# A change to a kernel

A Trainium2 kernel in raw Bass. Each change is traced through the code before it is run; then its result is given, and at the end why.

## The inputs

From the reference program:

~~~python
kernel_name = 'mk_rec_standalone_d1_rec_r8_0d486d'
~~~

The reference program's inputs, by name, type and shape:

~~~text
r_cont_features: float32 [1024, 20]
r_item_id: int32 [1024]
r_past_interactions: int32 [1024, 10]
r_price_rank: int32 [1024]
r_city: int32 [1024]
r_last_item: int32 [1024]
r_impression_index: int32 [1024]
r_past_interactions_sess: int32 [1024, 30]
r_past_actions_sess: int32 [1024, 30]
r_last_click_item: int32 [1024]
r_last_click_impression: int32 [1024]
r_last_interact_index: int32 [1024]
r_neighbor_prices: float32 [1024, 25]
r_city_platform: int32 [1024]
L0_rec_mask: bool [1024, 10]
L0_rec_emb_item: float32 [62500, 128]
L0_rec_emb_price: float32 [30, 128]
L0_rec_emb_city: float32 [6250, 128]
L0_rec_emb_imp: float32 [30, 128]
L0_rec_emb_act: float32 [10, 128]
L0_rec_emb_cp: float32 [7500, 128]
L0_rec_gru_wih0: float32 [2, 192, 256]
L0_rec_gru_whh0: float32 [2, 192, 64]
L0_rec_gru_bih0: float32 [2, 192]
L0_rec_gru_bhh0: float32 [2, 192]
L0_rec_gru_wih1: float32 [2, 192, 128]
L0_rec_gru_whh1: float32 [2, 192, 64]
L0_rec_gru_bih1: float32 [2, 192]
L0_rec_gru_bhh1: float32 [2, 192]
L0_rec_bn_g: float32 [1920]
L0_rec_bn_b: float32 [1920]
L0_rec_w1: float32 [1852, 1920]
L0_rec_b1: float32 [1852]
L0_rec_w2: float32 [256, 1920]
L0_rec_b2: float32 [256]
L0_rec_wout: float32 [256]
L0_rec_bout: float32 []
~~~

## The kernel

This version passes the check below. Parts that the changes do not touch are left out, as marked.

~~~python
from contextlib import ExitStack
import concourse.bass as bass
from concourse import mybir
ALU = mybir.AluOpType
ACT = mybir.ActivationFunctionType
F32 = mybir.dt.float32
F32R = mybir.dt.float32r
BF16 = mybir.dt.bfloat16
I32 = mybir.dt.int32
U32 = mybir.dt.uint32
P = 128
H = 64
T = 30
B = 1024
BT = B // P
C = 2
CW = B // C
PAIRS = T // 2
PEEL = 3
OWN = PAIRS - PEEL
NPAST = 10
STATS_END = T // 2 + 7
FT = 15
MT = 15
H1 = 1852
N2 = 256
EPS = 1e-5
V_ITEM, V_CITY, V_CP, V_PRICE, V_IMP, V_ACT = 62500, 6250, 7500, 30, 30, 10
SMALL = T + 4
G_ITEM, G_LAST, G_LCI, G_CITY, G_CP, G_POOL = range(6)
(X_PRICE, X_IMP, X_LCIMP, X_LII, X_ITEM, X_POOL, X_CITY, X_LAST, X_LCI, X_CP, X_INTER, X_ILAST, X_ILC, X_IMPL,
 X_SESS) = range(FT)
REFERENCE_TILES = (X_ITEM, X_POOL, X_PRICE, X_CITY, X_LAST, X_IMP, X_INTER, X_ILAST, X_SESS, X_LCI, X_LCIMP,
                   X_LII, X_ILC, X_IMPL, X_CP)
NS = 4
FD = FT - NS
NG = FT - 1
EARLY = 8
ROWS = 96
V_SMALL = 30
R_SECOND, R_CONT, R_CONT2, R_SUM2, R_NEIGH, R_SQ = 0, 1, 32, 64, 65, 96
N_CONT, N_NEIGH = 20, 25
def rec_kernel(nc, d, out):
    xT_dram = nc.dram_tensor("session_x_T", (T, P, B), F32, kind="Internal").ap()
    h0_dram = nc.dram_tensor("layer0_h_T", (T, P, B), F32, kind="Internal").ap()
    small_dram = nc.dram_tensor("small_ids", (SMALL, B), BF16, kind="Internal").ap()
    ctx = ExitStack()
    with ctx:
        def sb(name, shape, dt=F32):
            return ctx.enter_context(nc.sbuf_tensor(name, shape, dt))
        def sem(name):
            return ctx.enter_context(nc.semaphore(name))
        ident = sb("ident", [P, P])
        ones = sb("ones", [P, 1])
# ... lines 55 to 69 left out
        emb_n = sb("emb_n", [P, NS, V_SMALL])
# ... lines 71 to 76 left out
        prime = sb("prime", [1, 16])
        NCOL = T + NPAST + 5
# ... lines 79 to 81 left out
        other = sb("other", [P, B])
# ... lines 83 to 86 left out
        tmp = sb("tmp", [P, FT])
# ... lines 88 to 92 left out
        with nc.sbuf_tensor("XH", [P, FT, B], F32) as XH:
# ... lines 94 to 96 left out
        with ExitStack() as gru:
            def gb(name, shape, dt=F32):
                return gru.enter_context(nc.sbuf_tensor(name, shape, dt))
# ... lines 100 to 106 left out
            E = gb("E", [P, 6, BT, P])
# ... lines 108 to 110 left out
        y_lo = sb("y_lo", [P, B], F32R)
        w2_hi = sb("w2_hi", [P, N2], F32R)
        w2_lo = sb("w2_lo", [P, N2], F32R)
        x_hi = sb("x_hi", [P, FD, B], F32R)
        w_hi = sb("w_hi", [P, 2, FD, P], F32R)
        w_lo = sb("w_lo", [P, 2, FD, P], F32R)
        tab = sb("tab", [ROWS, 2, NS * P], BF16)
        tab_mid = sb("tab_mid", [V_SMALL, NS * P], BF16)
        sb("space", [P, 3 * P * 2])
        feat_oh = sb("feat_oh", [ROWS, NS, B], BF16)
        tab_rest = sb("tab_rest", [V_SMALL, 2, NS * P])
        xs = work[:, 0:4 * B].rearrange("p (par f b) -> p par f b", par=2, f=2)
        xe = work[:, 4 * B:8 * B].rearrange("p (par f b) -> p par f b", par=2, f=2)
        ring = work[:, 8 * B:12 * B].rearrange("p (par f t e) -> p par f t e", par=2, f=2, t=BT)
        gate_tiles = ([XH[:, k, :] for k in (9, 10, 11, 12)], [xe[:, k // 2, k % 2, :] for k in range(4)])
        r, z, n, zc = ([tiles[k].rearrange("p (c b) -> p c b", c=C) for tiles in gate_tiles] for k in range(4))
# ... lines 127 to 136 left out
        part = XH[0:V_ACT, 5, 0:3 * 6 * H // 2].bitcast(BF16).rearrange("p (k n) -> p k n", k=3)
        emb_rest = XH[0:30, 9, 0:2 * 2 * P].rearrange("p (k e n) -> p k e n", k=2, e=2)
        emb_part = XH[0:30, 10, 0:3 * P].bitcast(BF16).rearrange("p (k e n) -> p k e n", k=3, e=2)
        feat_rows = XH[0:ROWS, 4:6, :].rearrange("p a b -> p (a b)").bitcast(BF16).rearrange("p (k b) -> p k b", k=4)
        sum2 = h1[0:1, 0, :]
        h2 = h1
        y = other[0:1, :]
        ps = ctx.enter_context(nc.psum_tensor("ps", [P, 8, CW], F32))
        ps_r, ps_z, ps_xn = ps[:, 0:2, :], ps[:, 2:4, :], ps[:, 4:6, :]
        ps_t = ps[:, 7, :]
        def ps_hn(c, own):
            return ps[:, 6 + c * own, :]
        s_pre_w = sem("weights_loaded")
# ... lines 150 to 159 left out
        s_fpool = sem("past_column_pooled")
# ... lines 161 to 173 left out
        s_hhi, s_hlo, s_wsp = sem("h_high_part"), sem("h_low_part"), sem("recurrent_weights_split")
        s_max = sem("session_max")
        s_ft, s_fe = sem("feature_product"), [sem("feature_evacuated_by_act"), sem("feature_evacuated_by_dve")]
        s_frow = sem("feature_rows_loaded")
        s_foh = sem("feature_onehots")
        s_fx = sem("feature_norm_steps")
        s_stat = sem("feature_statistics")
        s_feat = sem("all_features_but_session")
        s_pw = sem("pool_feature_step")
        s_acc = sem("row_sums_accumulated")
        s_rows = sem("row_sums")
        s_sum = sem("sum_rows_placed")
        s_plo = sem("early_features_split")
        s_oth = sem("other_rows")
        s_c2 = sem("cont_squared")
        s_sqrt = sem("deviation")
# ... lines 190 to 196 left out
        s_embn = sem("small_tables_normalised")
        s_tp = sem("table_product")
        s_tab = sem("table_parts")
# ... lines 200 to 212 left out
        N_W = 20
        L1N = 2 * T
        def col(j):
            return ids_ok[:, j * BT:(j + 1) * BT]
        block = ctx.enter_context(nc.Block())
        @block.sync
        def _(sp):
# ... lines 220 to 222 left out
            for dst, src in ((ident[:], d["ident"]), (cmp_act[:], d["cmp_act"]), (cmp_emb[:], d["cmp_emb"]),
# ... lines 224 to 227 left out
                             (bn1[:], d["bn1"]), (bn2[:], d["bn2"]), (b1[:], d["b1"]), (b2[:], d["b2"])):
                sp.dma_start(dst, src).then_inc(s_pre_w, 16)
            sp.wait_ge(s_dve, 1)
            for l in range(2):
# ... lines 232 to 241 left out
            def load_x(S, par):
                sp.dma_start(xs[:, par, 0, :], xT_dram[S]).then_inc(s_xs[par], 16)
                sp.dma_start(xs[:, par, 1, :], xT_dram[T - 1 - S]).then_inc(s_xs[par], 16)
            def load_actions(S, par):
                sp.dma_start(act_rows[0:32, par, :], small_dram[S].partition_broadcast(32)).then_inc(s_ar[par], 16)
                sp.dma_start(act_rows[32:64, par, :], small_dram[T - 1 - S].partition_broadcast(32)).then_inc(s_ar[par], 16)
            def load1(S, par):
                sp.dma_start(xs[:, par, 0, :], h0_dram[S]).then_inc(s_xs[par], 16)
                sp.dma_start(xs[:, par, 1, :], h0_dram[T - 1 - S]).then_inc(s_xs[par], 16)
            def store_h(S):
                for c in range(C):
                    sp.wait_ge(s_h, 2 * S + c + 3)
                    sp.dma_start(h0_dram[S, 0:H, c * CW:(c + 1) * CW], h[0:H, c, :]).then_inc(s_hs[c], 16)
                    sp.dma_start(h0_dram[T - 1 - S, H:P, c * CW:(c + 1) * CW], h[H:P, c, :]).then_inc(s_hs[c], 16)
# ... lines 256 to 259 left out
            with sp.Fori(0, (T // 2 - PEEL) // 2) as i:
                for u in range(2):
                    S = i * 2 + u
# ... lines 263 to 283 left out
            with sp.Fori((T // 2 - PEEL) // 2, T // 2 - 1) as i:
                for u in range(2):
                    S = i * 2 + u
# ... lines 287 to 302 left out
            with sp.Fori(0, T // 2 - 1) as i:
                for u in range(2):
                    S = i * 2 + u
# ... lines 306 to 325 left out
        def _(pool):
            pool.wait_ge(s_idok, 3)
            def gather(dst, idx, table, done):
                pool.indirect_dma_start(dst, None, table,
                                        bass.IndirectOffsetOnAxis(ap=idx.bitcast(U32), axis=0)).then_inc(done, 16)
            def gather_pair(j, par, first=False):
                nc.gpsimd.tensor_copy(ids_now[:, par, :], ids_ok[:, bass.ds(j * (2 * BT), 2 * BT)]).then_inc(s_now, 1)
                pool.wait_ge(s_now, j + 1)
                pool.sem_inc(s_tick_pool, 1)
                for f in range(2):
                    for b in range(BT):
                        gather(ring[:, par, f, b, :], ids_now[:, par, f * BT + b:f * BT + b + 1], d["emb_item"],
                               s_gath[par])
# ... lines 339 to 350 left out
            def past_column(k):
                pool.wait_ge(s_fpool, k)
                nc.gpsimd.tensor_copy(ids_now[:, 1, 0:BT], ids_ok[:, bass.ds((k + T) * BT, BT)]).then_inc(s_fnow, 1)
                pool.wait_ge(s_fnow, k)
                pool.sem_inc(s_tick_pool, 1)
                for b in range(BT):
                    gather(ring[:, 0, 0, b, :], ids_now[:, 1, b:b + 1], d["emb_item"], s_fring)
# ... lines 358 to 365 left out
            G = nc.gpsimd
            steps = [0]
            def link(ins):
                ins.then_inc(s_pw, 1)
                steps[0] += 1
                pool.wait_ge(s_pw, steps[0])
# ... lines 372 to 399 left out
        def _(pe):
# ... lines 401 to 404 left out
            def transpose_quarter(q, par, w_gath, w_ev):
                if q == 0:
                    pe.wait_ge(s_gath[par], w_gath)
                pe.wait_ge(s_ev, w_ev)
                f, half = q // 2, q % 2
                for k in range(4):
                    last = nc.tensor.transpose(ps_t[:, k * P:(k + 1) * P], ring[:, par, f, 4 * half + k, :], ident[:])
                last.then_inc(s_t, 1)
            def x_product(l, c, par, N):
                pe.wait_ge(s_zc, N + 1)
                pe.wait_ge(s_t2, N + 1)
                for g, bank in enumerate((ps_r, ps_z, ps_xn)):
                    for f in range(2):
                        last = nc.tensor.matmul(bank[f * H:(f + 1) * H, c, :], wx[l][:, f, g, :],
                                                xs[:, par, f, c * CW:(c + 1) * CW], start=True,
                                                stop=(l == 1 and g == 2), skip_group_check=True)
                if l == 0:
                    for g, bank in enumerate((ps_r, ps_z, ps_xn)):
                        last = nc.tensor.matmul(bank[:, c, :], act_tab[:, g, :],
                                                onehot[:, par, c * CW:(c + 1) * CW], start=False, stop=(g == 2),
                                                skip_group_check=True)
                last.then_inc(s_px, 1)
            def h_product(l, c, N, own):
                def part(w, rhs, g, bank, start=False, stop=False):
                    return nc.tensor.matmul(bank, w[:, l, g, :], rhs[:, c, :], start=start, stop=stop,
                                            skip_group_check=True)
                pe.wait_ge(s_hhi, N + 1 + 2 * l)
                for w in (wh_lo, wh_hi):
                    part(w, h_hi, 0, ps_r[:, c, :])
                if not own:
                    pe.wait_ge(s_t1, N + 1)
                part(wh_lo, h_hi, 2, ps_hn(c, own), start=True)
                part(wh_hi, h_hi, 2, ps_hn(c, own))
                pe.wait_ge(s_hlo, N + 1 + 2 * l)
                part(wh_hi, h_lo, 0, ps_r[:, c, :], stop=True).then_inc(s_pr, 1)
                part(wh_hi, h_lo, 2, ps_hn(c, own), stop=True).then_inc(s_phn, 1)
                for w in (wh_lo, wh_hi):
                    part(w, h_hi, 1, ps_z[:, c, :])
                part(wh_hi, h_lo, 1, ps_z[:, c, :], stop=True).then_inc(s_pz, 1)
            for j in range(PEEL):
                for q in range(4):
# ... lines 446 to 448 left out
            with pe.Fori(0, (T // 2 - PEEL) // 2) as i:
                for u in range(2):
                    S = i * 2 + u
# ... lines 452 to 463 left out
            pe.wait_ge(s_ev, 4 * PAIRS + 1)
            pe.wait_ge(s_t1, 2 * OWN + 1)
            with pe.Fori((T // 2 - PEEL) // 2, T // 2) as i:
                for u in range(2):
                    S = i * 2 + u
                    pe.wait_ge(s_xs[u], (i + 1) * 32)
                    pe.wait_ge(s_oh, S + 1)
                    for c in range(C):
                        x_product(0, c, u, S * 2 + c)
                        h_product(0, c, S * 2 + c, 1)
            pe.wait_ge(s_fgath, 16 * BT * 5)
            pe.wait_ge(s_fpool, NPAST)
            pe.wait_ge(s_foh, 1)
            pe.wait_ge(s_h, 2 * T + 2)
            for k, (slot, x) in enumerate(FEATURES):
                if k >= 4:
                    pe.wait_ge(s_fe[k % 2], (k - 4) // 2 + 1)
                for half in range(2):
                    bank = ps[:, 2 * (k % 4) + half, :]
                    if k < 6:
                        for q in range(4):
                            last = nc.tensor.transpose(bank[:, q * P:(q + 1) * P], E[:, slot, 4 * half + q, :], ident[:])
                    else:
                        last = nc.tensor.matmul(bank, emb_tab[:, slot, :], feat_oh[:, k - 6, half * CW:(half + 1) * CW],
# ... lines 488 to 491 left out
            with pe.Fori(T // 2, T) as i:
                for u in range(2):
                    S = i * 2 + u
                    pe.wait_ge(s_xs[u], (i + 1) * 32)
                    for c in range(C):
                        x_product(1, c, u, S * 2 + c)
                        h_product(1, c, S * 2 + c, 1)
            def table_product(par, w_w1, w_m1e):
                pe.wait_ge(s_w1[par], w_w1)
                pe.wait_ge(s_m1e, w_m1e)
                for t in range(NS):
                    last = nc.tensor.matmul(ps[0:V_SMALL, 4 + 2 * par, t * P:(t + 1) * P], emb_n[:, t, :],
                                            w1r[:, par, t, :], start=True, stop=True)
                last.then_inc(s_tp, 1)
            def feature_products(par, half, k):
                bank, cols = ps[:, 4 + 2 * par + half, :], slice(half * CW, (half + 1) * CW)
                for w, x in ((w_lo, x_hi), (w_hi, x_lo), (w_hi, x_hi)):
                    nc.tensor.matmul(bank, w[:, par, k, :], x[:, k, cols], start=(k == 0 and w is w_lo), stop=False,
                                     skip_group_check=True)
            def onehot_products(par, half):
                for t in range(NS):
                    last = nc.tensor.matmul(ps[:, 4 + 2 * par + half, :], tab[:, par, t * P:(t + 1) * P],
                                            feat_oh[:, t, half * CW:(half + 1) * CW], start=False, stop=(t == NS - 1),
                                            skip_group_check=True)
                last.then_inc(s_m1, 1)
            def dense1(m, par, w_w1, w_m1e):
                pe.wait_ge(s_lo, m + 1)
                pe.wait_ge(s_tab, 6 * m + 6)
                for half in range(2):
                    for k in range(FD):
                        feature_products(par, half, k)
                    onehot_products(par, half)
                    if half == 0:
                        table_product(1 - par, w_w1, w_m1e)
            def dense2(n, start=False, stop=False):
                pe.wait_ge(s_ylo, n + 1)
                for w, x in ((w2_lo, y_hi), (w2_hi, y_lo), (w2_hi, y_hi)):
                    for m2 in range(2):
                        for half in range(2):
                            last = nc.tensor.matmul(ps[:, 2 * m2 + half, :], w[:, m2 * P:(m2 + 1) * P],
                                                    x[:, half * CW:(half + 1) * CW], start=(start and w is w2_lo),
                                                    stop=(stop and w is w2_hi and x is y_hi), skip_group_check=True)
                last.then_inc(s_m2, 1)
            pe.wait_ge(s_embn, 1)
            pe.wait_ge(s_max, 2 * T + 2)
            table_product(0, 16, 2)
            table_product(1, 16, 2)
            pe.wait_ge(s_acc, 1)
            for k in range(2):
                for half in range(2):
                    last = nc.tensor.matmul(ps[0:1, 2 * k + half, :], ones[:], acc[:, k, half * CW:(half + 1) * CW],
                                            start=True, stop=True)
            last.then_inc(s_rows, 1)
            pe.wait_ge(s_lo, 1)
            for k in range(FD):
                if k < EARLY:
                    pe.wait_ge(s_plo, k + 1)
                else:
                    pe.wait_ge(s_app, k - EARLY + 1)
                for half in range(2):
                    if k == 0 and half == 0:
                        pe.wait_ge(s_tab, 6)
                    feature_products(0, half, k)
            for half in range(2):
                onehot_products(0, half)
            dense2(1, start=True)
            with pe.Fori(0, MT // 2) as i:
                for u in range(2):
                    m = i * 2 + u
                    dense1(m + 1, 1 - u, i * 16 + 32, m * 2 + 4)
# ... lines 562 to 570 left out
        def _(act):
            act.wait_ge(s_pre_w, 16 * N_W)
            act.wait_ge(s_dve, 5)
            def evacuate(j, q, par):
                act.wait_ge(s_t, j * 4 + q + 1)
                nc.scalar.activation(xe[:, par, q // 2, (q % 2) * CW:(q % 2 + 1) * CW], ps_t, ACT.Copy).then_inc(s_ev, 1)
            def store_pair(j, par):
                act.wait_ge(s_ev, j * 4 + 5)
                act.dma_start(xT_dram[j], xe[:, par, 0, :]).then_inc(s_xd[par], 16)
                act.dma_start(xT_dram[T - 1 - j], xe[:, par, 1, :]).then_inc(s_xd[par], 16)
            def gates(l, c, N):
                act.wait_ge(s_pr, N + 1)
                nc.scalar.activation(r[l][:, c, :], ps_r[:, c, :], ACT.Sigmoid, bias=brz[:, l, 0:1]).then_inc(s_r, 1)
                act.wait_ge(s_pz, N + 1)
                nc.scalar.activation(z[l][:, c, :], ps_z[:, c, :], ACT.Sigmoid, bias=brz[:, l, 1:2]).then_inc(s_z, 1)
                nc.scalar.activation(zc[l][:, c, :], ps_z[:, c, :], ACT.Sigmoid, bias=brz_neg[:, l, 1:2], scale=-1.0)\
                    .then_inc(s_zc, 1)
            def new(l, c, N):
                act.wait_ge(s_t2, N + 3)
                nc.scalar.activation(n[l][:, c, :], t_buf[:, c, :], ACT.Tanh, bias=bih[:, l, 2:3]).then_inc(s_n, 1)
            def high(l, c, N):
                act.wait_ge(s_h, N + 3 + 2 * l)
                nc.scalar.activation(h_hi[:, c, :], h[:, c, :], ACT.Copy).then_inc(s_hhi, 1)
            nc.scalar.activation(y[:, 0:1], ones[0:1, :], ACT.Sigmoid)
            for j in range(PEEL):
                if j >= 2:
                    act.wait_ge(s_xd[j % 2], 32 * (j // 2) + 1)
                for q in range(4):
                    evacuate(j, q, j % 2)
                store_pair(j, j % 2)
            with act.Fori(0, (T // 2 - PEEL) // 2) as i:
                for u in range(2):
                    S = i * 2 + u
# ... lines 604 to 615 left out
                    high(0, 1, S * 2 + 1)
            def chain_steps(l, first, end):
                with act.Fori(first, end) as i:
                    for u in range(2):
                        for c in range(C):
                            gates(l, c, i * 4 + 2 * u + c)
                            new(l, c, i * 4 + 2 * u + c)
                            high(l, c, i * 4 + 2 * u + c)
# ... lines 624 to 626 left out
                bk = 2 * (k % 4)
                nc.scalar.activation(XH[:, FEATURES[k][1], :], ps[:, bk:bk + 2, :].rearrange("p a b -> p (a b)"),
                                     ACT.Copy).then_inc(s_fe[0], 1)
            act.wait_ge(s_xd[0], 32 * 8 + 1)
            act.wait_ge(s_xd[1], 32 * 7 + 1)
            chain_steps(1, T // 2, STATS_END)
            act.wait_ge(s_oth, 80)
            nc.scalar.activation(other[R_CONT2:R_CONT2 + N_CONT, :], other[R_CONT2:R_CONT2 + N_CONT, :], ACT.Square)\
                .then_inc(s_c2, 1)
            act.wait_ge(s_fx, 2)
            nc.scalar.activation(tmp[:, 0:NG], tmp[:, 0:NG], ACT.Sqrt).then_inc(s_sqrt, 1)
            chain_steps(1, STATS_END, T)
            act.wait_ge(s_max, 2 * T + 2)
            def split_hi(m, par, w_w1, w_m1):
                act.wait_ge(s_w1[par], w_w1)
                if w_m1 is not None:
                    act.wait_ge(s_m1, w_m1)
                nc.scalar.activation(w_hi[:, par], w1r[:, par, NS:FT], ACT.Copy).then_inc(s_hi, 1)
            split_hi(0, 0, 16, None)
            act.wait_ge(s_plo, EARLY + 1)
            for k in range(EARLY, FD):
                if k == FD - 1:
                    act.wait_ge(s_fx, 9)
                    nc.scalar.activation(tmp[:, NG:FT], tmp[:, NG:FT], ACT.Sqrt).then_inc(s_sqrt, 1)
                    act.wait_ge(s_fx, 13)
                    nc.scalar.activation(XH[:, X_SESS, :], XH[:, X_SESS, :], ACT.Identity, bias=std[:, NG:FT],
                                         scale=ac[:, 0, NG:FT]).then_inc(s_nact, 1)
                    act.wait_ge(s_nact, 1)
                nc.scalar.activation(x_hi[:, k, :], XH[:, NS + k, :], ACT.Copy).then_inc(s_xhi, 1)
            act.wait_ge(s_rows, 1)
            nc.scalar.activation(sum2, ps[0:1, 0:2, :].rearrange("p a b -> p (a b)"), ACT.Square).then_inc(s_sum, 1)
            nc.scalar.activation(other[R_SQ:R_SQ + 1, :], ps[0:1, 2:4, :].rearrange("p a b -> p (a b)"), ACT.Copy)\
                .then_inc(s_sum, 1)
            split_hi(1, 1, 16, None)
            def deviation(par, w_bn):
                act.wait_ge(s_bn, w_bn)
                nc.scalar.activation(fold2[:, par, 0:1], fold2[:, par, 0:1], ACT.Sqrt).then_inc(s_dev, 1)
            def second_high(n, src):
                act.wait_ge(s_norm, n)
                act.sem_inc(s_tick_act, 1)
                if not isinstance(n, int) or n > 1:
                    act.wait_ge(s_m2, n - 1)
                nc.scalar.activation(y_hi[:], src, ACT.Copy).then_inc(s_yhi, 1)
            def relu1(m, par):
                act.wait_ge(s_ylo, m + 1)
                for half in range(2):
                    act.wait_ge(s_m1, m * 2 + half + 1)
                    act.sem_inc(s_tick_act, 1)
                    nc.scalar.activation(h1[:, par, half * CW:(half + 1) * CW], ps[:, 4 + 2 * par + half, :], ACT.Relu,
                                         bias=b1[:, bass.ds(m, 1)]).then_inc(s_m1e, 1)
                deviation(par, m * 7 + 10)
# ... lines 678 to 696 left out
        def _(dve):
            V = nc.vector
# ... lines 699 to 710 left out
            V.memset(prime[:, 1:2], 0.0).then_inc(s_t1, 1)
            V.memset(prime[:, 2:3], 0.0).then_inc(s_ev, 1)
            for c in range(C):
                V.memset(prime[:, 6 + c:7 + c], 0.0).then_inc(s_hs[c], 1)
                V.memset(prime[:, 10 + c:11 + c], 0.0).then_inc(s_m1e, 1)
                V.memset(prime[:, 8 + c:9 + c], 0.0).then_inc(s_xd[c], 1)
            V.memset(prime[:, 5:6], 0.0).then_inc(s_fpool, 1)
            V.memset(prime[:, 3:4], 0.0).then_inc(s_px, 2)
            V.memset(prime[:, 13:14], 0.0).then_inc(s_ylo, 1)
            V.memset(XH[:, X_SESS, :], -3.0e38).then_inc(s_max, 2)
            dve.wait_ge(s_ids, 48)
# ... lines 722 to 743 left out
            dve.wait_ge(s_dve, 3)
            V.tensor_scalar(brz_neg[:], brz[:], -1.0, None, ALU.mult).then_inc(s_dve, 2)
            dve.wait_ge(s_tabps, 1)
            count = [5]
            def link(ins):
                ins.then_inc(s_dve, 1)
                count[0] += 1
                dve.wait_ge(s_dve, count[0])
            for parts, rest, src in ((part, part_rest, ps_hn(0, 0)[0:V_ACT, 0:384]), (emb_part, emb_rest, emb_s[:])):
# ... lines 753 to 756 left out
                link(V.tensor_copy(parts[:, 2], rest[:, 1]))
            V.memset(prime[:, 4:5], 0.0).then_inc(s_tabps, 1)
            def build_onehot(S, par, w_rows):
                dve.wait_ge(s_ar[par], w_rows)
                dve.wait_ge(s_px, S * 2)
                V.tensor_scalar(onehot[:, par, :], act_rows[:, par, :], cmp_act[:], None, ALU.is_equal).then_inc(s_oh, 1)
            def cell(l, c, N, w_store, own=1):
                dve.wait_ge(s_r, N + 1)
                dve.wait_ge(s_phn, N + 1)
                V.scalar_tensor_tensor(t_buf[:, c, :], ps_hn(c, own), bhh[:, l, 2:3], r[l][:, c, :], ALU.add, ALU.mult)\
                    .then_inc(s_t1, 1)
                dve.wait_ge(s_t1, N + 2)
                V.tensor_tensor(t_buf[:, c, :], t_buf[:, c, :], ps_xn[:, c, :], ALU.add).then_inc(s_t2, 1)
                dve.wait_ge(s_z, N + 1)
                V.tensor_tensor(zh[:, c, :], z[l][:, c, :], h[:, c, :], ALU.mult).then_inc(s_zh, 1)
                dve.wait_ge(s_zh, N + 1)
                dve.wait_ge(s_zc, N + 3)
                dve.wait_ge(s_n, N + 1)
                V.tensor_tensor(n[l][:, c, :], n[l][:, c, :], zc[l][:, c, :], ALU.mult).then_inc(s_m, 1)
                dve.wait_ge(s_m, N + 1)
                if w_store is not None:
                    dve.wait_ge(s_hs[c], w_store)
                V.tensor_tensor(h[:, c, :], n[l][:, c, :], zh[:, c, :], ALU.add).then_inc(s_h, 1)
            def low(l, c, N):
                dve.wait_ge(s_hhi, N + 3 + 2 * l)
                V.tensor_tensor(h_lo[:, c, :], h[:, c, :], h_hi[:, c, :], ALU.subtract).then_inc(s_hlo, 1)
            build_onehot(0, 0, 32)
            def past_max(k):
                dve.wait_ge(s_fring, (k + 1) * (16 * BT))
                dve.wait_ge(s_fpool, k)
                V.tensor_tensor(E[:, G_POOL], E[:, G_POOL], ring[:, 0, 0], ALU.max).then_inc(s_fpool, 1)
            with dve.Fori(0, OWN // 2) as i:
                for u in range(2):
                    S = i * 2 + u
                    cell(0, 0, S * 2, S * 32 + 1, 0)
                    build_onehot(S + 1, (u + 1) % 2, (i + (u + 1) // 2 + 1) * 32)
                    low(0, 0, S * 2)
                    cell(0, 1, S * 2 + 1, S * 32 + 1, 0)
                    low(0, 1, S * 2 + 1)
            with dve.Fori(OWN // 2, T // 2 - 1) as i:
                for u in range(2):
                    S = i * 2 + u
                    cell(0, 0, S * 2, S * 32 + 1)
                    build_onehot(S + 1, (u + 1) % 2, (i + (u + 1) // 2 + 1) * 32)
                    low(0, 0, S * 2)
                    cell(0, 1, S * 2 + 1, S * 32 + 1)
                    low(0, 1, S * 2 + 1)
                past_max(i - (T // 2 - NPAST))
            dve.wait_ge(s_frow, 64)
            dve.wait_ge(s_t, 4 * PAIRS)
            V.tensor_scalar(feat_oh[:, :, :], feat_rows[:, :, :], cmp_emb[:], None, ALU.is_equal).then_inc(s_foh, 1)
            cell(0, 0, 2 * (T - 2), 32 * (T - 2) + 1)
            build_onehot(T - 1, 1, 32 * (T // 2))
            low(0, 0, 2 * (T - 2))
            cell(0, 1, 2 * (T - 2) + 1, 32 * (T - 2) + 1)
            low(0, 1, 2 * (T - 2) + 1)
            for c in range(C):
                cell(0, c, 2 * (T - 1) + c, 32 * (T - 1) + 1)
                low(0, c, 2 * (T - 1) + c)
            past_max(NPAST - 1)
            for k in range(1, 10, 2):
                dve.wait_ge(s_ft, k + 1)
                bk = 2 * (k % 4)
                V.tensor_copy(XH[:, FEATURES[k][1], :], ps[:, bk:bk + 2, :].rearrange("p a b -> p (a b)"))\
                    .then_inc(s_fe[1], 1)
            for c in range(C):
                dve.wait_ge(s_hs[c], 32 * T + 1)
            dve.wait_ge(s_hlo, 2 * T + 2)
            V.memset(h[:], 0.0).then_inc(s_h, 2)
            V.memset(h_hi[:].bitcast(F32), 0.0).then_inc(s_hhi, 2)
            V.memset(h_lo[:].bitcast(F32), 0.0).then_inc(s_hlo, 2)
            def cell_max(c, N):
                cell(1, c, N, None)
                dve.wait_ge(s_h, N + 5)
                dve.wait_ge(s_max, N - (2 * T - 2))
                V.tensor_tensor(XH[:, X_SESS, c * CW:(c + 1) * CW], XH[:, X_SESS, c * CW:(c + 1) * CW],
                                h[:, c, :], ALU.max).then_inc(s_max, 1)
                low(1, c, N)
            def chain_steps(first, end, with_stats):
                with dve.Fori(first, end) as i:
                    for u in range(2):
                        for c in range(C):
                            cell_max(c, i * 4 + 2 * u + c)
                            if with_stats:
                                k = i * 2 + (u - T)
                                V.bn_stats(st[:, bass.ds(k, 1), c, :], XH[:, bass.ds(k, 1), c * CW:(c + 1) * CW])
            dve.wait_ge(s_fe[0], 5)
            chain_steps(T // 2, T // 2 + 3, True)
            dve.wait_ge(s_feat, 1)
            chain_steps(T // 2 + 3, STATS_END, True)
            def fold(a, b, at, w_sqrt):
                dve.wait_ge(s_fx, at)
                V.tensor_scalar(tmp[:, a:b], mv1[:, a:b, 1], EPS, None, ALU.add).then_inc(s_fx, 1)
                dve.wait_ge(s_sqrt, w_sqrt)
                V.reciprocal(std[:, a:b], tmp[:, a:b]).then_inc(s_fx, 1)
                dve.wait_ge(s_fx, at + 2)
                V.tensor_tensor(ac[:, 0, a:b], std[:, a:b], bn1[:, 0, a:b], ALU.mult).then_inc(s_fx, 1)
                dve.wait_ge(s_fx, at + 3)
                V.tensor_tensor(ac[:, 1, a:b], ac[:, 0, a:b], mv1[:, a:b, 0], ALU.mult).then_inc(s_fx, 1)
                dve.wait_ge(s_fx, at + 4)
                V.tensor_tensor(std[:, a:b], bn1[:, 1, a:b], ac[:, 1, a:b], ALU.subtract).then_inc(s_fx, 1)
            V.memset(prime[:, 14:15], 0.0).then_inc(s_stat, 1)
            dve.wait_ge(s_stat, 1)
            for k in range(NG):
                last = V.bn_aggr(mv1[:, k, :], st[:, k, :, :].rearrange("p a b -> p (a b)"))
            last.then_inc(s_fx, 1)
            fold(0, NG, 1, 1)
            chain_steps(STATS_END, T, False)
            def split_lo(m, par, w_m1):
                if w_m1 is not None:
                    dve.wait_ge(s_m1, w_m1)
                dve.wait_ge(s_hi, m + 1)
                V.tensor_tensor(w_lo[:, par], w1r[:, par, NS:FT], w_hi[:, par], ALU.subtract).then_inc(s_lo, 1)
            def normalise(par, m, src, col, at):
                for half in range(2):
                    if m is not None:
                        dve.wait_ge(s_m1e, m * 2 + half + 3)
                    last = V.bn_stats(st2[:, par, half, :], src[:, half * CW:(half + 1) * CW])
                last.then_inc(s_bn, 1)
                dve.wait_ge(s_bn, at + 1)
                dve.sem_inc(s_tick_dve, 1)
                V.bn_aggr(mv2[:, par, :], st2[:, par].rearrange("p a b -> p (a b)")).then_inc(s_bn, 1)
                dve.wait_ge(s_bn, at + 2)
                V.tensor_scalar(fold2[:, par, 0:1], mv2[:, par, 1:2], EPS, None, ALU.add).then_inc(s_bn, 1)
                dve.wait_ge(s_dev, 1 if m is None else m + 2)
                V.reciprocal(fold2[:, par, 1:2], fold2[:, par, 0:1]).then_inc(s_bn, 1)
                dve.wait_ge(s_bn, at + 4)
                V.tensor_tensor(fold2[:, par, 2:3], fold2[:, par, 1:2], bn2[:, 0, col], ALU.mult).then_inc(s_bn, 1)
                dve.wait_ge(s_bn, at + 5)
                V.tensor_tensor(fold2[:, par, 3:4], fold2[:, par, 2:3], mv2[:, par, 0:1], ALU.mult).then_inc(s_bn, 1)
                dve.wait_ge(s_bn, at + 6)
                V.tensor_tensor(fold2[:, par, 4:5], bn2[:, 1, col], fold2[:, par, 3:4], ALU.subtract).then_inc(s_bn, 1)
                dve.wait_ge(s_bn, at + 7)
                V.tensor_scalar(src, src, fold2[:, par, 2:3], fold2[:, par, 4:5], ALU.mult, ALU.add).then_inc(s_norm, 1)
            def tables(m, par, w_m1):
                def step(k, ins):
                    ins.then_inc(s_tab, 1)
                    dve.wait_ge(s_tab, m * 6 + k)
                    dve.sem_inc(s_tick_dve, 1)
                dve.wait_ge(s_tp, m + 1)
                dve.sem_inc(s_tick_dve, 1)
                if w_m1 is not None:
                    dve.wait_ge(s_m1, w_m1)
                src = ps[0:V_SMALL, 4 + 2 * par, :]
                step(1, V.tensor_copy(tab[0:V_SMALL, par, :], src))
                step(2, V.tensor_tensor(tab_rest[:, 0, :], src, tab[0:V_SMALL, par, :], ALU.subtract))
                step(3, V.tensor_copy(tab_mid[:], tab_rest[:, 0, :]))
                V.tensor_copy(tab[32:32 + V_SMALL, par, :], tab_mid[:]).then_inc(s_tab, 1)
                step(5, V.tensor_tensor(tab_rest[:, 1, :], tab_rest[:, 0, :], tab_mid[:], ALU.subtract))
                V.tensor_copy(tab[64:64 + V_SMALL, par, :], tab_rest[:, 1, :]).then_inc(s_tab, 1)
            def second_low(n, slot, w_w2, src):
                dve.wait_ge(s_w2[slot], w_w2)
                dve.sem_inc(s_tick_dve, 1)
                if not isinstance(n, int) or n > 1:
                    dve.wait_ge(s_m2, n - 1)
                V.tensor_copy(w2_hi[:], w2r[:, slot, :]).then_inc(s_w2hi, 1)
                dve.wait_ge(s_yhi, n)
                V.tensor_tensor(y_lo[:], src, y_hi[:], ALU.subtract)
                dve.wait_ge(s_w2hi, n)
                V.tensor_tensor(w2_lo[:], w2r[:, slot, :], w2_hi[:], ALU.subtract).then_inc(s_ylo, 1)
            dve.wait_ge(s_max, 2 * T + 2)
            split_lo(0, 0, None)
            for half in range(2):
                last = V.bn_stats(st[:, X_SESS, half, :], XH[:, X_SESS, half * CW:(half + 1) * CW])
            last.then_inc(s_fx, 1)
            dve.wait_ge(s_fx, 7)
            V.bn_aggr(mv1[:, X_SESS, :], st[:, X_SESS].rearrange("p a b -> p (a b)")).then_inc(s_fx, 1)
            fold(NG, FT, 8, 2)
            dve.wait_ge(s_rows, 1)
            V.memset(tab[:], 0.0).then_inc(s_embn, 1)
            dve.wait_ge(s_embn, 2)
            tables(0, 0, None)
            for k in range(EARLY, FD):
                dve.wait_ge(s_xhi, k - EARLY + 1)
                V.tensor_tensor(x_lo[:, k, :], XH[:, NS + k, :], x_hi[:, k, :], ALU.subtract).then_inc(s_app, 1)
            dve.wait_ge(s_sum, 2)
            V.tensor_copy(other[R_SUM2:R_SUM2 + 1, :], sum2).then_inc(s_sum, 1)
            V.tensor_tensor(other[R_SECOND:R_SECOND + 1, :], sum2, ps[0:1, 2:4, :].rearrange("p a b -> p (a b)"),
                            ALU.subtract).then_inc(s_sum, 1)
# ... lines 936 to 940 left out
            tables(1, 1, None)
            dve.wait_ge(s_c2, 2)
            normalise(0, None, other[:], slice(MT, MT + 1), 0)
            second_low(1, 2, 16, other[:])
# ... lines 945 to 947 left out
                    normalise(u, m, h1[:, u, :], bass.ds(m, 1), m * 7 + 7)
                    second_low(m + 2, u, (i + 1) * 16, h1[:, u, :])
                    split_lo(m + 2, u, m * 2 + 2)
                    tables(m + 2, u, m * 2 + 2)
            normalise(0, MT - 1, h1[:, 0, :], slice(MT - 1, MT), 7 * MT)
            second_low(MT + 1, 0, 16 * (MT // 2 + 1), h1[:, 0, :])
FEATURES = ((G_ITEM, X_ITEM), (G_POOL, X_POOL), (G_LAST, X_LAST), (G_LCI, X_LCI), (G_CITY, X_CITY), (G_CP, X_CP),
            (0, X_PRICE), (1, X_IMP), (1, X_LCIMP), (1, X_LII))
def kernel(**a):
    import numpy as np
    import concourse.bacc as bacc
    from concourse import mybir
    from concourse.bass_utils import run_bass_kernel_spmd
    v = {k: np.asarray(x) for k, x in a.items()}
    def w(name):
        return v["L0_rec_" + name]
    def tiles(x):
        x = x.reshape(B, -1)
        return x.reshape(BT, P, -1).transpose(1, 2, 0)
# ... lines 967 to 975 left out
    def wih(x):
        return x.transpose(2, 0, 1).reshape(x.shape[2], 2, 3, H)
    def gates(x0, x1):
        return np.stack([x.reshape(2, 3, H).transpose(0, 2, 1).reshape(P, 3) for x in (x0, x1)], axis=1)
    def other(x, axis):
        x = np.moveaxis(x, axis, 0)
        res = np.zeros((MT * P + P,) + x.shape[1:], x.dtype)
        res[0:H1] = x[N_CONT:N_CONT + H1]
        o = MT * P
        e = N_CONT + H1
        res[o + R_CONT:o + R_CONT + N_CONT] = x[0:N_CONT]
        for k, dst in enumerate((R_SUM2, R_SQ, R_SECOND)):
            res[o + dst] = x[e + k]
        res[o + R_CONT2:o + R_CONT2 + N_CONT] = x[e + 3:e + 3 + N_CONT]
        res[o + R_NEIGH:o + R_NEIGH + N_NEIGH] = x[e + 3 + N_CONT:]
        return res
# ... lines 992 to 1029 left out
    aps = {k: nc.dram_tensor("in_" + k, x.shape, mybir.dt.from_np(x.dtype), kind="ExternalInput").ap()
           for k, x in arrays.items()}
    out = nc.dram_tensor("out", (1, B), F32, kind="ExternalOutput").ap()
# ... lines 1033 to 1036 left out
~~~

## The check

Each version is built for the chip and then run in the instruction-level simulator with its race detector on. The run must end, and the outputs must be finite and agree with the reference within bounds. A version can fail by a data race, a semaphore race, a deadlock, NaN or inf, wrong values, a read of memory that it has not written, or a refusal by the build. The simulator fills memory that was never written with NaN and refuses most reads of bytes that still belong to an earlier tile.

## Change 1, to the kernel above

~~~diff
--- before.py
+++ after.py
@@ -114,10 +114,10 @@
         x_hi = sb("x_hi", [P, FD, B], F32R)
         w_hi = sb("w_hi", [P, 2, FD, P], F32R)
         w_lo = sb("w_lo", [P, 2, FD, P], F32R)
+        sb("space", [P, 6 * P * 2])
+        feat_oh = sb("feat_oh", [ROWS, NS, B], BF16)
         tab = sb("tab", [ROWS, 2, NS * P], BF16)
         tab_mid = sb("tab_mid", [V_SMALL, NS * P], BF16)
-        sb("space", [P, 3 * P * 2])
-        feat_oh = sb("feat_oh", [ROWS, NS, B], BF16)
         tab_rest = sb("tab_rest", [V_SMALL, 2, NS * P])
         xs = work[:, 0:4 * B].rearrange("p (par f b) -> p par f b", par=2, f=2)
         xe = work[:, 4 * B:8 * B].rearrange("p (par f b) -> p par f b", par=2, f=2)
@@ -140,7 +140,7 @@
         feat_rows = XH[0:ROWS, 4:6, :].rearrange("p a b -> p (a b)").bitcast(BF16).rearrange("p (k b) -> p k b", k=4)
         sum2 = h1[0:1, 0, :]
         h2 = h1
-        y = other[0:1, :]
+        y = tab_rest[0:1].rearrange("p a b -> p (a b)")
         ps = ctx.enter_context(nc.psum_tensor("ps", [P, 8, CW], F32))
         ps_r, ps_z, ps_xn = ps[:, 0:2, :], ps[:, 2:4, :], ps[:, 4:6, :]
         ps_t = ps[:, 7, :]
@@ -472,12 +472,13 @@
                         x_product(0, c, u, S * 2 + c)
                         h_product(0, c, S * 2 + c, 1)
             pe.wait_ge(s_fgath, 16 * BT * 5)
-            pe.wait_ge(s_fpool, NPAST)
             pe.wait_ge(s_foh, 1)
             pe.wait_ge(s_h, 2 * T + 2)
             for k, (slot, x) in enumerate(FEATURES):
                 if k >= 4:
                     pe.wait_ge(s_fe[k % 2], (k - 4) // 2 + 1)
+                if slot == G_POOL and k < 6:
+                    pe.wait_ge(s_fpool, NPAST)
                 for half in range(2):
                     bank = ps[:, 2 * (k % 4) + half, :]
                     if k < 6:
@@ -496,11 +497,12 @@
                     for c in range(C):
                         x_product(1, c, u, S * 2 + c)
                         h_product(1, c, S * 2 + c, 1)
-            def table_product(par, w_w1, w_m1e):
+            def table_product(par, w_w1, w_m1e, bank=None):
+                bank = 4 + 2 * par if bank is None else bank
                 pe.wait_ge(s_w1[par], w_w1)
                 pe.wait_ge(s_m1e, w_m1e)
                 for t in range(NS):
-                    last = nc.tensor.matmul(ps[0:V_SMALL, 4 + 2 * par, t * P:(t + 1) * P], emb_n[:, t, :],
+                    last = nc.tensor.matmul(ps[0:V_SMALL, bank, t * P:(t + 1) * P], emb_n[:, t, :],
                                             w1r[:, par, t, :], start=True, stop=True)
                 last.then_inc(s_tp, 1)
             def feature_products(par, half, k):
@@ -534,8 +536,7 @@
                 last.then_inc(s_m2, 1)
             pe.wait_ge(s_embn, 1)
             pe.wait_ge(s_max, 2 * T + 2)
-            table_product(0, 16, 2)
-            table_product(1, 16, 2)
+            table_product(0, 16, 2, 6)
             pe.wait_ge(s_acc, 1)
             for k in range(2):
                 for half in range(2):
@@ -549,9 +550,9 @@
                 else:
                     pe.wait_ge(s_app, k - EARLY + 1)
                 for half in range(2):
-                    if k == 0 and half == 0:
-                        pe.wait_ge(s_tab, 6)
                     feature_products(0, half, k)
+            pe.wait_ge(s_tab, 6)
+            table_product(1, 16, 2)
             for half in range(2):
                 onehot_products(0, half)
             dense2(1, start=True)
@@ -591,7 +592,7 @@
             def high(l, c, N):
                 act.wait_ge(s_h, N + 3 + 2 * l)
                 nc.scalar.activation(h_hi[:, c, :], h[:, c, :], ACT.Copy).then_inc(s_hhi, 1)
-            nc.scalar.activation(y[:, 0:1], ones[0:1, :], ACT.Sigmoid)
+            nc.scalar.activation(prime[:, 15:16], ones[0:1, :], ACT.Sigmoid)
             for j in range(PEEL):
                 if j >= 2:
                     act.wait_ge(s_xd[j % 2], 32 * (j // 2) + 1)
@@ -630,12 +631,19 @@
             act.wait_ge(s_xd[0], 32 * 8 + 1)
             act.wait_ge(s_xd[1], 32 * 7 + 1)
             chain_steps(1, T // 2, STATS_END)
-            act.wait_ge(s_oth, 80)
-            nc.scalar.activation(other[R_CONT2:R_CONT2 + N_CONT, :], other[R_CONT2:R_CONT2 + N_CONT, :], ACT.Square)\
-                .then_inc(s_c2, 1)
-            act.wait_ge(s_fx, 2)
-            nc.scalar.activation(tmp[:, 0:NG], tmp[:, 0:NG], ACT.Sqrt).then_inc(s_sqrt, 1)
-            chain_steps(1, STATS_END, T)
+            N_MID = 4 * STATS_END
+            for N in range(N_MID, N_MID + 4):
+                gates(1, N % 2, N)
+                if N == N_MID:
+                    act.wait_ge(s_oth, 80)
+                    nc.scalar.activation(other[R_CONT2:R_CONT2 + N_CONT, :], other[R_CONT2:R_CONT2 + N_CONT, :],
+                                         ACT.Square).then_inc(s_c2, 1)
+                    act.wait_ge(s_fx, 2)
+                    nc.scalar.activation(tmp[:, 0:NG], tmp[:, 0:NG], ACT.Sqrt).then_inc(s_sqrt, 1)
+                    nc.scalar.activation(prime[:, 15:16], ones[0:1, :], ACT.Sigmoid)
+                new(1, N % 2, N)
+                high(1, N % 2, N)
+            chain_steps(1, STATS_END + 1, T)
             act.wait_ge(s_max, 2 * T + 2)
             def split_hi(m, par, w_w1, w_m1):
                 act.wait_ge(s_w1[par], w_w1)
@@ -760,15 +768,18 @@
                 dve.wait_ge(s_ar[par], w_rows)
                 dve.wait_ge(s_px, S * 2)
                 V.tensor_scalar(onehot[:, par, :], act_rows[:, par, :], cmp_act[:], None, ALU.is_equal).then_inc(s_oh, 1)
-            def cell(l, c, N, w_store, own=1):
+            def head(l, c, N, own=1):
                 dve.wait_ge(s_r, N + 1)
                 dve.wait_ge(s_phn, N + 1)
                 V.scalar_tensor_tensor(t_buf[:, c, :], ps_hn(c, own), bhh[:, l, 2:3], r[l][:, c, :], ALU.add, ALU.mult)\
                     .then_inc(s_t1, 1)
+            def cell(l, c, N, w_store, extra=None):
                 dve.wait_ge(s_t1, N + 2)
                 V.tensor_tensor(t_buf[:, c, :], t_buf[:, c, :], ps_xn[:, c, :], ALU.add).then_inc(s_t2, 1)
                 dve.wait_ge(s_z, N + 1)
                 V.tensor_tensor(zh[:, c, :], z[l][:, c, :], h[:, c, :], ALU.mult).then_inc(s_zh, 1)
+                if extra is not None:
+                    extra()
                 dve.wait_ge(s_zh, N + 1)
                 dve.wait_ge(s_zc, N + 3)
                 dve.wait_ge(s_n, N + 1)
@@ -785,34 +796,35 @@
                 dve.wait_ge(s_fring, (k + 1) * (16 * BT))
                 dve.wait_ge(s_fpool, k)
                 V.tensor_tensor(E[:, G_POOL], E[:, G_POOL], ring[:, 0, 0], ALU.max).then_inc(s_fpool, 1)
-            with dve.Fori(0, OWN // 2) as i:
-                for u in range(2):
-                    S = i * 2 + u
-                    cell(0, 0, S * 2, S * 32 + 1, 0)
-                    build_onehot(S + 1, (u + 1) % 2, (i + (u + 1) // 2 + 1) * 32)
-                    low(0, 0, S * 2)
-                    cell(0, 1, S * 2 + 1, S * 32 + 1, 0)
-                    low(0, 1, S * 2 + 1)
-            with dve.Fori(OWN // 2, T // 2 - 1) as i:
-                for u in range(2):
-                    S = i * 2 + u
-                    cell(0, 0, S * 2, S * 32 + 1)
-                    build_onehot(S + 1, (u + 1) % 2, (i + (u + 1) // 2 + 1) * 32)
-                    low(0, 0, S * 2)
-                    cell(0, 1, S * 2 + 1, S * 32 + 1)
-                    low(0, 1, S * 2 + 1)
-                past_max(i - (T // 2 - NPAST))
+            def chain_steps0(first, end, own, with_past=False):
+                with dve.Fori(first, end) as i:
+                    for u in range(2):
+                        S = i * 2 + u
+                        cell(0, 0, S * 2, S * 32 + 1)
+                        head(0, 1, S * 2 + 1, own)
+                        low(0, 0, S * 2)
+                        build_onehot(S + 1, (u + 1) % 2, (i + (u + 1) // 2 + 1) * 32)
+                        cell(0, 1, S * 2 + 1, S * 32 + 1)
+                        head(0, 0, S * 2 + 2, own)
+                        low(0, 1, S * 2 + 1)
+                    if with_past:
+                        past_max(i - (T // 2 - NPAST + 1))
+            head(0, 0, 0, 0)
+            chain_steps0(0, OWN // 2, 0)
+            chain_steps0(OWN // 2, OWN // 2 + 1, 1)
+            chain_steps0(OWN // 2 + 1, T // 2 - 1, 1, with_past=True)
+            past_max(NPAST - 2)
             dve.wait_ge(s_frow, 64)
             dve.wait_ge(s_t, 4 * PAIRS)
             V.tensor_scalar(feat_oh[:, :, :], feat_rows[:, :, :], cmp_emb[:], None, ALU.is_equal).then_inc(s_foh, 1)
-            cell(0, 0, 2 * (T - 2), 32 * (T - 2) + 1)
-            build_onehot(T - 1, 1, 32 * (T // 2))
-            low(0, 0, 2 * (T - 2))
-            cell(0, 1, 2 * (T - 2) + 1, 32 * (T - 2) + 1)
-            low(0, 1, 2 * (T - 2) + 1)
-            for c in range(C):
-                cell(0, c, 2 * (T - 1) + c, 32 * (T - 1) + 1)
-                low(0, c, 2 * (T - 1) + c)
+            N_LAST = 2 * T - 1
+            for N in range(N_LAST - 3, N_LAST + 1):
+                cell(0, N % 2, N, 32 * (N // 2) + 1)
+                if N < N_LAST:
+                    head(0, (N + 1) % 2, N + 1)
+                low(0, N % 2, N)
+                if N == N_LAST - 3:
+                    build_onehot(T - 1, 1, 32 * (T // 2))
             past_max(NPAST - 1)
             for k in range(1, 10, 2):
                 dve.wait_ge(s_ft, k + 1)
@@ -825,25 +837,28 @@
             V.memset(h[:], 0.0).then_inc(s_h, 2)
             V.memset(h_hi[:].bitcast(F32), 0.0).then_inc(s_hhi, 2)
             V.memset(h_lo[:].bitcast(F32), 0.0).then_inc(s_hlo, 2)
-            def cell_max(c, N):
-                cell(1, c, N, None)
+            def cell_max(c, N, stats=None, last=False):
+                cell(1, c, N, None, stats)
+                if not last:
+                    head(1, 1 - c, N + 1)
+                low(1, c, N)
                 dve.wait_ge(s_h, N + 5)
                 dve.wait_ge(s_max, N - (2 * T - 2))
                 V.tensor_tensor(XH[:, X_SESS, c * CW:(c + 1) * CW], XH[:, X_SESS, c * CW:(c + 1) * CW],
                                 h[:, c, :], ALU.max).then_inc(s_max, 1)
-                low(1, c, N)
-            def chain_steps(first, end, with_stats):
+            def chain_steps1(first, end, with_stats):
                 with dve.Fori(first, end) as i:
                     for u in range(2):
                         for c in range(C):
-                            cell_max(c, i * 4 + 2 * u + c)
-                            if with_stats:
-                                k = i * 2 + (u - T)
+                            k = i * 2 + (u - T)
+                            def stats():
                                 V.bn_stats(st[:, bass.ds(k, 1), c, :], XH[:, bass.ds(k, 1), c * CW:(c + 1) * CW])
+                            cell_max(c, i * 4 + 2 * u + c, stats if with_stats else None)
+            head(1, 0, 2 * T)
             dve.wait_ge(s_fe[0], 5)
-            chain_steps(T // 2, T // 2 + 3, True)
+            chain_steps1(T // 2, T // 2 + 3, True)
             dve.wait_ge(s_feat, 1)
-            chain_steps(T // 2 + 3, STATS_END, True)
+            chain_steps1(T // 2 + 3, STATS_END, True)
             def fold(a, b, at, w_sqrt):
                 dve.wait_ge(s_fx, at)
                 V.tensor_scalar(tmp[:, a:b], mv1[:, a:b, 1], EPS, None, ALU.add).then_inc(s_fx, 1)
@@ -861,7 +876,9 @@
                 last = V.bn_aggr(mv1[:, k, :], st[:, k, :, :].rearrange("p a b -> p (a b)"))
             last.then_inc(s_fx, 1)
             fold(0, NG, 1, 1)
-            chain_steps(STATS_END, T, False)
+            chain_steps1(STATS_END, T - 1, False)
+            for N in range(4 * T - 4, 4 * T):
+                cell_max(N % 2, N, None, N == 4 * T - 1)
             def split_lo(m, par, w_m1):
                 if w_m1 is not None:
                     dve.wait_ge(s_m1, w_m1)
@@ -888,7 +905,7 @@
                 V.tensor_tensor(fold2[:, par, 4:5], bn2[:, 1, col], fold2[:, par, 3:4], ALU.subtract).then_inc(s_bn, 1)
                 dve.wait_ge(s_bn, at + 7)
                 V.tensor_scalar(src, src, fold2[:, par, 2:3], fold2[:, par, 4:5], ALU.mult, ALU.add).then_inc(s_norm, 1)
-            def tables(m, par, w_m1):
+            def tables(m, par, w_m1, bank=None):
                 def step(k, ins):
                     ins.then_inc(s_tab, 1)
                     dve.wait_ge(s_tab, m * 6 + k)
@@ -897,7 +914,7 @@
                 dve.sem_inc(s_tick_dve, 1)
                 if w_m1 is not None:
                     dve.wait_ge(s_m1, w_m1)
-                src = ps[0:V_SMALL, 4 + 2 * par, :]
+                src = ps[0:V_SMALL, 4 + 2 * par if bank is None else bank, :]
                 step(1, V.tensor_copy(tab[0:V_SMALL, par, :], src))
                 step(2, V.tensor_tensor(tab_rest[:, 0, :], src, tab[0:V_SMALL, par, :], ALU.subtract))
                 step(3, V.tensor_copy(tab_mid[:], tab_rest[:, 0, :]))
@@ -915,6 +932,7 @@
                 dve.wait_ge(s_w2hi, n)
                 V.tensor_tensor(w2_lo[:], w2r[:, slot, :], w2_hi[:], ALU.subtract).then_inc(s_ylo, 1)
             dve.wait_ge(s_max, 2 * T + 2)
+            V.memset(tab[:], 0.0).then_inc(s_embn, 1)
             split_lo(0, 0, None)
             for half in range(2):
                 last = V.bn_stats(st[:, X_SESS, half, :], XH[:, X_SESS, half * CW:(half + 1) * CW])
@@ -922,10 +940,8 @@
             dve.wait_ge(s_fx, 7)
             V.bn_aggr(mv1[:, X_SESS, :], st[:, X_SESS].rearrange("p a b -> p (a b)")).then_inc(s_fx, 1)
             fold(NG, FT, 8, 2)
-            dve.wait_ge(s_rows, 1)
-            V.memset(tab[:], 0.0).then_inc(s_embn, 1)
             dve.wait_ge(s_embn, 2)
-            tables(0, 0, None)
+            tables(0, 0, None, 6)
             for k in range(EARLY, FD):
                 dve.wait_ge(s_xhi, k - EARLY + 1)
                 V.tensor_tensor(x_lo[:, k, :], XH[:, NS + k, :], x_hi[:, k, :], ALU.subtract).then_inc(s_app, 1)
@@ -951,7 +967,7 @@
                     tables(m + 2, u, m * 2 + 2)
             normalise(0, MT - 1, h1[:, 0, :], slice(MT - 1, MT), 7 * MT)
             second_low(MT + 1, 0, 16 * (MT // 2 + 1), h1[:, 0, :])
-FEATURES = ((G_ITEM, X_ITEM), (G_POOL, X_POOL), (G_LAST, X_LAST), (G_LCI, X_LCI), (G_CITY, X_CITY), (G_CP, X_CP),
+FEATURES = ((G_ITEM, X_ITEM), (G_LAST, X_LAST), (G_LCI, X_LCI), (G_CITY, X_CITY), (G_CP, X_CP), (G_POOL, X_POOL),
             (0, X_PRICE), (1, X_IMP), (1, X_LCIMP), (1, X_LII))
 def kernel(**a):
     import numpy as np
~~~

### Trace

1. Hunks in order.
- SBUF layout: `space` grows from 3072 to 6144 bytes per partition; `feat_oh` goes before `tab` and `tab_mid`.
- `y` becomes a view of `tab_rest`.
- PE features: the `s_fpool` wait moves to the G_POOL product.
- `table_product` takes a bank; par 0 uses bank 6, and par 1 moves behind `s_tab` 6 and the feature products.
- ACT warm-up writes `prime[:, 15:16]`.
- ACT unrolls N = 88..91, with the squares and the Sqrt after the first gates.
- DVE `head` is split from `cell` and issued one step ahead; `past_max` is re-indexed; `bn_stats` runs inside the cell; `low` goes before the max.
- `tables(0, 0, None, 6)`; the `tab` memset moves from behind `s_rows` to directly behind `s_max`.
- FEATURES: G_POOL moves from k = 1 to k = 5.

2. Layout. Old `feat_oh` lay after `w_lo` at 2048 (`tab`) + 1024 (`tab_mid`) + 3072 = 6144 bytes. New: 6144 bytes of `space`. Its address is unchanged, so its early write overlaps whatever it overlapped before. `tab`, `tab_mid` and `tab_rest` end 3072 bytes later; the total cannot be formed, since the other allocations are partly left out. `y` has 2·512 = 1024 fp32 on partition 0, the right count. Its final use is left out, but the last `tables` writes to `tab_rest` come before the last `normalise`.

3. Is `tab` memset over a live GRU buffer? DVE is past `dve.wait_ge(s_max, 2 * T + 2)`: the last head waited `s_phn`, the last cell waited `s_n` and `s_zc`, and the last `low` waited `s_hhi`. The PE, ACT and DVE chain accesses are therefore finished. E's gathered features were read before layer 1 could complete. No live chain tile remains.

4. `head` ahead, layer 0. `s_t1` starts at 1. `h_product` for N waits `s_hlo` N+1, and `low(N-1)` brings it to N+2, `low(N-2)` to N+1. DVE issues cell(N), head(N+1), low(N). head(N+1) needs `s_phn` N+2, hence `s_hlo` N+2, which is low(N-1), already issued. First trip: head(0), cell(0), head(1) needs `s_hlo` 2, the initial value. No cycle there.

5. One-hot: head(2S+2) needs x_product of S+1, hence `s_oh` S+2. `build_onehot(S+1)` is issued before cell(2S+1) and head(2S+2). Its wait `s_px` 2(S+1) is met by the initial 2 plus products up to 2S-1. At the end N = 56 builds 29 before head(58). That holds.

6. Bank switch: the last own=0 trip is S = 11, which issues head for N = 24 with own=0, c = 0, bank 6. PE writes 24 with own=1 into 6 + 0·1 = 6. N = 25 uses bank 7 on both sides. `pe.wait_ge(s_t1, 25)` needs heads 0..23, all issued earlier. The banks agree.

7. `past_max`: i = 7..13 gives k = 1..7, then 8, then 9. That is nine calls on an initial 1, reaching 10 = NPAST. G_POOL at k = 5 is still guarded by `pe.wait_ge(s_fpool, NPAST)`.

8. FEATURES: X_CP (tile 9, layer 0's `r`) is now evacuated by ACT at k = 4. PE issued that product after `s_h` 2T+2, after the last head read `r`. X_POOL goes through DVE before `bn_stats` of tile 5. Pool's waits on `s_fe` lie in left-out lines.

9. ACT at N_MID = 88. DVE's i = 21 ends with head(88), which needs `s_r` 89, before `fold`. ACT runs `gates(1, 0, 88)` first, then waits `s_fx` 2, which `fold` supplies; Sqrt then releases DVE. new(88) needs `s_t2` from cell(88), after `fold`. The old order would have locked; the new one does not. The tail covers 116..119 and leaves out the head after 119.

10. Bank 6 for the tables: the earlier reader is head(118), finished by `s_max`. par 1 rewrites bank 6 only after `pe.wait_ge(s_tab, 6)`, and `tables(0)` read it before that. `tables(0)` waits `s_tp` 1, which precedes that wait on PE, so there is no cycle. Feature products use banks 4 and 5, row sums 0 to 3.

11. Who can meet PE's `pe.wait_ge(s_embn, 1)`? The semaphore is "small_tables_normalised", and PE reads `emb_n` next. DVE waits `s_embn` 2 after its own `V.memset(tab[:], 0.0).then_inc(s_embn, 1)`, so one increment comes from the normalisation of `emb_n` and one from the memset. The normaliser needs the fold's `ac` and `std`; DVE's printed lines between fold and that wait do not touch `emb_n`, nor do ACT's. It therefore sits on another engine, most likely Pool, whose lines are left out.

12. Formerly the memset was behind `dve.wait_ge(s_rows, 1)`. PE raises `s_rows` after both table products, hence after its `s_embn` wait. Only the normaliser could then supply the 1. The removed block took that wait with it.

13. Now the memset waits only on `s_max` 2T+2 = 62, reached by DVE's own maxes. PE's `s_embn` wait comes after the last h_product is issued, and nothing makes the memset follow it. Does another chain put the normaliser before the memset? On DVE the last chain steps (N = 88..119) wait on `s_r`, `s_phn`, `s_t1`, `s_z`, `s_zh`, `s_zc`, `s_n`, `s_m`, `s_hhi`, `s_h` and `s_max`, supplied by PE, ACT and DVE. `s_feat` is waited before the fold, so it is too early. `s_plo` is waited by ACT only after `s_max`, and DVE does not need that ACT work before the memset.

14. So count 1 can come from the memset while `emb_n` is not normalised; PE's following `s_max` wait is met too. `table_product(0, 16, 2, 6)` could then read `emb_n` while it is being written. The engines are independent processors ordered only by semaphores, as the Trainium skill's architecture page states. In the likely timing the normaliser finishes during the last 32 cells, so values would probably be right; the wait nonetheless has two unordered suppliers. DVE's own wait for 2 is sound, needing both.

15. Remaining: `prime[:, 15:16]` is not used by any other printed line, and between its two writes on ACT, ACT waits on `s_t2`, which DVE raises only after waiting for ACT's gates. The operands are legal.

16. Weighing: deadlock counts, banks and indices close. The fault is the `s_embn` wait for 1 that either the memset or the normaliser can meet. It holds on every schedule as a missing order, while the bad `emb_n` read needs a late normaliser. The forecast is a semaphore race at `pe.wait_ge(s_embn, 1)`.

Verdict before the run: it fails with a semaphore race (chance of passing: 9 in 100).

### Result

The version failed with a semaphore race.

~~~text
SemaphoreRace: DVE (I-3723) increments semaphore 167:small_tables_normalised from 1 to 2 and is not ordered after PE (I-1790)'s wait for it >= 1, which can be met by Pool (I-1169) (incremented it to 1) and also by this update: on hardware the wait may pass after either.
~~~

## Trying a fix

Steps 11 to 14 found this fault. I-3723 is DVE's moved `tab` memset, raising semaphore 167 (`s_embn`) from 1 to 2; I-1169 is Pool's increment to 1; I-1790 is PE's wait for 1. PE must wait for both increments, 2.

~~~diff
--- before.py
+++ after.py
@@ -535,5 +535,5 @@
                                                     stop=(stop and w is w2_hi and x is y_hi), skip_group_check=True)
                 last.then_inc(s_m2, 1)
-            pe.wait_ge(s_embn, 1)
+            pe.wait_ge(s_embn, 2)
             pe.wait_ge(s_max, 2 * T + 2)
             table_product(0, 16, 2, 6)
~~~

With 2, PE passes only after both Pool's increment and DVE's, so neither can stand in for the other. No cycle opens: the memset needs `s_max` 62, fed by products PE has already issued, and PE waits for that count anyway. DVE's own wait for 2 is unaffected. The risk lies in left-out lines: another wait on `s_embn`, or a `w1r` reload tied to the moved table product. Passing is likely. Chance of passing: 83 in 100.

The patched version passed the check.

The patched version passed: with a wait for 2, neither increment alone lets PE through. It was not run on a chip. It adds more order than needed: `table_product` does not read `tab`, yet now waits for its memset, an overlap given up. So "PE must wait for both increments, 2" is too strong: a separate semaphore for the memset would also do. What left-out lines do with `s_embn` and `w1r` remained a guess.

## Why change 1 failed

An increment that a wait did not count is safe if it is ordered after that wait, or after the increments that the wait counted. Before the change `dve.wait_ge(s_rows, 1)` gave the first order; the moved memset had neither. On a chip a late Pool would let PE read `emb_n` before it is normalised, since engines are ordered only by semaphores (the Trainium skill's architecture page). That harm depends on timing.

The trace in hindsight. The deciding steps are 12 and 13, which hold. Of step 11's "most likely Pool, whose lines are left out", the message settles that Pool makes the increment to 1. That this increment follows the normalisation of `emb_n` is read from the semaphore's name, since Pool's lines are left out.

In step 2 the 3072 bytes hold only for the end of `tab_rest`, the last of the three: `tab` and `tab_mid` now lie behind `feat_oh` and each end 14336 bytes later, which does not bear on the verdict. In step 9, `i = 21` does not end with head(88): `low` and the max for N = 87 follow it, also before `fold`, so the step's conclusion stands.

Step 14's "values would probably be right" is not settled, since the result gives no values; the message does have Pool's increment first in that run. The patched version keeps the moved memset, the bank 6 products and the reordered cells, and passed in the simulator.

To carry over. When a change deletes a wait or moves an incrementing instruction earlier, list every supplier of each semaphore whose increments lose an order by it. Check for each smaller wait that every increment it does not count is still ordered after that wait or after the increments that it counts.
